# Two-layer multi-head self-attention over images, with group norm and residual

A Trainium2 kernel in raw Bass, and a series of changes to it. Each change is traced through the code, then its result is given.

The kernel runs 2 × IMAGES turns, one per layer and image, and each turn handles four head pairs in sixteen slots, two heads by eight query blocks. The tensor engine transposes softmax rows, computes scores, and fits the projections and the attention products of `schedule(p)` around them in two small PSUM banks, which `group_banks` deals out alternately. ScalarE takes the exponentials and most of the rounded HI parts, VectorE the maxima, the LO remainders and the sums, GpSimd the scaling of probabilities and further remainders, and the sync queue stages weights, stacks q and k, and loads and stores images. All five streams are ordered by semaphores used as tokens: `small_free` returns a bank, `to_act`, `to_dve` and `hi_out` pass results along, and `o_out`, `o_hi_done` and `o_split` guard the attention output `o_sum`. Each turn also normalises the next image, and the first turn drains a dummy predecessor into `y[0]`.

## The inputs

The reference program's inputs, by name, type and shape:

~~~text
x: float32 [8, 512, 32, 32]
L0_conv_gn_w: float32 [512]
L0_conv_gn_b: float32 [512]
L0_conv_qkv_w: float32 [1536, 512]
L0_conv_qkv_b: float32 [1536]
L0_conv_proj_w: float32 [512, 512]
L0_conv_proj_b: float32 [512]
L1_conv_w_qkv: float32 [512, 1536]
L1_conv_b_qkv: float32 [1536]
L1_conv_w_proj: float32 [512, 512]
L1_conv_b_proj: float32 [512]
~~~

## The kernel

This version passes the check below.

~~~python
from contextlib import ExitStack
import concourse.bass as bass
from concourse import mybir
F32 = mybir.dt.float32
F32R = mybir.dt.float32r
ALU = mybir.AluOpType
ACT = mybir.ActivationFunctionType
AX_X = mybir.AxisListType.X
P = 128
LAYERS = 2
HEADS = 8
BANK = 512
GROUPS = 32
EPS = 1e-6
HI, LO = 0, 1
SLOTS = 16
STATS_PAIR = 1
MEAN_SLOT, VAR_SLOT = 9, 15
NORM_PAIR = 2
NORM_SLOT = 6
X_SLOTS = [(2, 10, 0, 0), (2, 11, 0, 1), (2, 12, 0, 2), (2, 14, 0, 3),
           (2, 15, 1, 0), (3, 0, 1, 1), (3, 3, 1, 2), (3, 4, 1, 3)]
K_OUT_SLOT = 11
O_OUT_SLOTS = (1, 9)
ACC_OUT_SLOT = 4
SPLIT_W = {"v": (3, 4), "o": (6, 7), "q": (10, 11), "k": (14, 15)}
def head_of(u):
    return u % 2
def schedule(p):
    between, after = [None] * SLOTS, [None] * SLOTS
    for u in range(SLOTS):
        if u % 4 == 3:
            between[u] = ("pv", 0, u // 4)
        if u % 4 == 0:
            between[u] = ("pv", 1, (u // 4 - 1) % 4)
    after[0], between[1] = ("vt", 0), ("vt", 1)
    for c in range(4):
        after[2 + c] = ("proj", 1, c)
        after[10 + c] = ("proj", 0, c)
    for u, item in {2: ("q", 0), 5: ("q", 1), 6: ("v", 0), 9: ("k", 0), 10: ("k", 1), 14: ("v", 1)}.items():
        between[u] = item
    if p == STATS_PAIR:
        after[MEAN_SLOT], after[VAR_SLOT] = ("mean",), ("var",)
    return between, after
def group_banks():
    order = [(p, *item) for p in range(4) for pair in zip(*schedule(p)) for item in pair if item]
    assert len(order) % 2 == 0
    return {key: n % 2 for n, key in enumerate(order)}
Q_OUT_SLOT = 1 + schedule(0)[0].index(("q", 1))
def build(nc, x, w, b, gn, pb, y):
    IMAGES, C, T = x.shape
    KC = C // P
    PAIRS = HEADS // 2
    D = C // HEADS
    SCALE = float(D) ** -0.5
    HALF = T // 2
    NC8 = T // P
    TURNS = LAYERS * IMAGES
    assert D == 64 and KC == 4 and PAIRS == 4 and HALF == BANK and NC8 * 2 == SLOTS
    with ExitStack() as ctx:
        def sb(name, shape, dt=F32):
            return ctx.enter_context(nc.sbuf_tensor(name, shape, dt))
        def sem(name):
            return ctx.enter_context(nc.semaphore(name))
        xs = sb("xs", [P, 2, KC, T], F32R)
        raw = sb("raw", [P, KC, T])
        acc = sb("acc", [P, KC, T])
        wt = {n: sb(f"w_{n}", [P, 2, KC, P], F32R) for n in "qkvo"}
        stage = sb("w_stage", [P, KC, P])
        nat = sb("nat", [P, 2, T], F32R)
        qst = sb("q_stack", [P, 2, 2, T], F32R)
        khi = sb("k_hi", [P, 2, 2, T], F32R)
        klo = sb("k_lo", [P, 2, 2, T], F32R)
        vt = sb("v_channels", [P, T])
        vst = sb("v_pixels", [P, NC8, 4, D], F32R)
        probs = [sb(f"probs{i}", [P, T]) for i in range(4)]
        pt = [sb(f"probs_t{n}", [P, 2, NC8, 256], F32R) for n in ("hi", "lo")]
        o_half = sb("o_half", [P, 256])
        o_sum = sb("o_sum", [P, BANK])
        o_hi = sb("o_hi", [P, BANK], F32R)
        o_lo = sb("o_lo", [P, BANK], F32R)
        ident = sb("ident", [P, P])
        averager = sb("averager", [P, P])
        bias = sb("bias", [P, LAYERS * PAIRS, 3])
        gnw = sb("gnw", [P, LAYERS, KC])
        gnb = sb("gnb", [P, LAYERS, KC])
        gate = sb("gate", [P, LAYERS, 2])
        oscale = sb("oscale", [P, LAYERS])
        obias = sb("obias", [P, LAYERS, KC])
        stats = sb("stats", [P, KC, 2, 6])
        moments = sb("moments", [P, KC, 2])
        gmean = sb("gmean", [P, KC])
        cvar = sb("cvar", [P, KC])
        rstd = sb("rstd", [P, KC])
        power = sb("power", [P, KC])
        coef_a0 = sb("coef_a0", [P, KC])
        coef_a = sb("coef_a", [P, KC])
        coef_b = sb("coef_b", [P, KC])
        neg_max = sb("neg_max", [P, 2])
        row_sum = sb("row_sum", [P, 2])
        row_inv = sb("row_inv", [P, 4])
        ps_s = [ctx.enter_context(nc.psum_tensor(f"ps_scores{i}", [P, T], F32)) for i in range(2)]
        ps_t = ctx.enter_context(nc.psum_tensor("ps_transposed", [P, T], F32))
        ps_m = [ctx.enter_context(nc.psum_tensor(f"ps_small{i}", [P, BANK], F32)) for i in range(2)]
        scores_ready = sem("scores_ready")
        scores_free = sem("scores_free")
        max_ready = sem("max_ready")
        exp_done = sem("exp_done")
        inv_ready = sem("inv_ready")
        probs_ready = sem("probs_ready")
        t_ready = sem("t_ready")
        t_hi = sem("t_hi")
        t_lo = sem("t_lo")
        small_free = [sem(f"small_free{i}") for i in range(2)]
        to_act = sem("to_act")
        to_dve = sem("to_dve")
        hi_out = sem("hi_out")
        q_out = sem("q_out")
        k_out = sem("k_out")
        q_stacked = sem("q_stacked")
        k_stacked = sem("k_stacked")
        w_first = [sem(f"w_first{i}") for i in range(3)]
        stage_ready = sem("stage_ready")
        stage_used = sem("stage_used")
        wq_hi = sem("wq_hi")
        wq_lo = sem("wq_lo")
        w_hi = sem("w_hi")
        w_ready = {n: sem(f"w_ready_{n}") for n in "qkvo"}
        o_out = sem("o_out")
        o_hi_done = sem("o_hi_done")
        o_split = sem("o_split")
        acc_ready = [sem(f"acc_ready{c}") for c in range(KC)]
        acc_done = sem("acc_done")
        out_ready = sem("out_ready")
        stored = [sem(f"stored{c}") for c in range(KC)]
        raw_first = [sem(f"raw_first{c}") for c in range(KC)]
        raw_ready = sem("raw_ready")
        raw_used = sem("raw_used")
        dve_own = sem("dve_own")
        moments_ready = sem("moments_ready")
        var_ready = sem("var_ready")
        rstd_ready = sem("rstd_ready")
        coef_ready = sem("coef_ready")
        xn_ready = sem("xn_ready")
        x_hi = sem("x_hi")
        x_split = sem("x_split")
        params = sem("params")
        const_ready = sem("const_ready")
        pool_own = sem("pool_own")
        bank = group_banks()
        KINDS = "qkvo"
        def first_w(t, kind):
            at = acc[:, 2, 0:BANK] if kind == "v" else acc[:, t, KINDS.index(kind) * BANK:(KINDS.index(kind) + 1) * BANK]
            return at.rearrange("p (k m) -> p k m", k=KC)
        block = ctx.enter_context(nc.Block())
        @block.sync
        def _(sp):
            for c in range(KC):
                sp.dma_start(raw[:, c, :], x[0, c * P:(c + 1) * P, :]).then_inc(raw_first[c], 16)
            sp.dma_start(acc[:, 0, :], w[0, :, 0:2, :].rearrange("p s n -> p (s n)")).then_inc(w_first[0], 16)
            sp.dma_start(acc[:, 2, 0:BANK], w[0, :, 2, :]).then_inc(w_first[1], 16)
            sp.dma_start(bias[:], b.rearrange("t p j -> p t j")).then_inc(params, 16)
            sp.dma_start(gnw[:, 0, :], gn[0]).then_inc(params, 16)
            sp.dma_start(gnb[:, 0, :], gn[1]).then_inc(params, 16)
            sp.dma_start(obias[:], pb.rearrange("l p c -> p l c")).then_inc(params, 16)
            sp.dma_start(acc[:, 1, :], w[1, :, 0:2, :].rearrange("p s n -> p (s n)")).then_inc(w_first[2], 16)
            sp.dma_start(stage[:].rearrange("p k m -> p (k m)"), w[1, :, 2, :]).then_inc(stage_ready, 16)
            def stack_q(par):
                sp.wait_ge(q_out, 1).then_inc(q_out, -1)
                for h in range(2):
                    for part in (HI, LO):
                        sp.dma_start(qst[part * D:part * D + D, par, h, :].bitcast(F32), nat[h * D:h * D + D, part, :].bitcast(F32)).then_inc(q_stacked, 16)
            def stack_k(par):
                sp.wait_ge(k_out, 1).then_inc(k_out, -1)
                for h in range(2):
                    for dst, part in ((khi, HI), (klo, LO)):
                        for up in range(2):
                            sp.dma_start(dst[up * D:up * D + D, par, h, :].bitcast(F32), nat[h * D:h * D + D, part, :].bitcast(F32)).then_inc(k_stacked, 16)
            def stage_w(kind, t):
                sp.wait_ge(stage_used, 1).then_inc(stage_used, -1)
                sp.dma_start(stage[:].rearrange("p k m -> p (k m)"),
                             w[bass.ds(t, 1), :, KINDS.index(kind), :].rearrange("o p n -> (o p) n")).then_inc(stage_ready, 16)
            def store(c, at):
                sp.wait_ge(out_ready, 1).then_inc(out_ready, -1)
                sp.dma_start(y[bass.ds(at, 1), c * P:(c + 1) * P, :].rearrange("o p t -> (o p) t"), acc[:, c, :]).then_inc(stored[c], 16)
            def is_stored(c):
                sp.wait_ge(stored[c], 16).then_inc(stored[c], -16)
            def turn(i, layer, source, this, following, next_one):
                layer_next = (i + 1) // IMAGES % LAYERS
                for p in range(PAIRS):
                    g2 = layer * PAIRS + p + 2 if p < 2 else layer_next * PAIRS + p - 2
                    if p == 0:
                        sp.wait_ge(raw_used, 2 * KC).then_inc(raw_used, -2 * KC)
                        sp.dma_start(raw[:], following[bass.ds(next_one, 1)].rearrange("o (c p) t -> p (o c) t", p=P)).then_inc(raw_ready, 16)
                    stage_w("o", layer * PAIRS + p)
                    if p == 0:
                        store(0, i)
                    stack_q((p + 1) % 2)
                    if p == 0:
                        for c in range(1, KC):
                            store(c, i)
                            is_stored(c - 1)
                            sp.dma_start(acc[:, c - 1, :], source[bass.ds(this, 1), (c - 1) * P:c * P, :].rearrange("o p t -> (o p) t")).then_inc(acc_ready[c - 1], 16)
                    stage_w("q", g2)
                    if p == 0:
                        is_stored(KC - 1)
                        sp.dma_start(acc[:, KC - 1, :], source[bass.ds(this, 1), (KC - 1) * P:C, :].rearrange("o p t -> (o p) t")).then_inc(acc_ready[KC - 1], 16)
                    stack_k((p + 1) % 2)
                    stage_w("k", g2)
                    stage_w("v", g2)
            stack_q(0)
            stack_k(0)
            with sp.Fori(0, IMAGES - 1) as i:
                turn(i, 0, x, i, x, i + 1)
            with sp.Fori(IMAGES - 1, IMAGES) as i:
                turn(i, 0, x, i, y, i - IMAGES + 2)
            with sp.Fori(IMAGES, TURNS) as i:
                turn(i, 1, y, i - IMAGES + 1, y, (i + 1) % IMAGES + 1)
            for c in range(KC):
                store(c, TURNS)
            for c in range(KC):
                is_stored(c)
            sp.wait_ge(stage_ready, 16)
        @block.tensor
        def _(pe):
            def start_small(key):
                n = bank[key]
                pe.wait_ge(small_free[n], 1).then_inc(small_free[n], -1)
                return ps_m[n]
            def project_in(kind, key, half):
                if half == 0:
                    pe.wait_ge(w_ready[kind], 1).then_inc(w_ready[kind], -1)
                out = start_small(key)
                cols = slice(half * HALF, (half + 1) * HALF)
                terms = [(wl, xl, k) for k in range(KC) for wl, xl in ((HI, HI), (HI, LO), (LO, HI))]
                for n, (wl, xl, k) in enumerate(terms):
                    last = nc.tensor.matmul(out[:], wt[kind][:, wl, k, :], xs[:, xl, k, cols], start=n == 0, stop=n == len(terms) - 1)
                last.then_inc(to_act, 1)
            def scores(u, par):
                pe.wait_ge(scores_free, 1).then_inc(scores_free, -1)
                h, qb = head_of(u), u // 2
                for half in range(2):
                    cols = slice(half * HALF, (half + 1) * HALF)
                    for n, k in enumerate((khi, klo)):
                        last = nc.tensor.matmul(ps_s[u % 2][:, cols], qst[:, par, h, qb * P:(qb + 1) * P], k[:, par, h, cols], start=n == 0, stop=n == 1)
                last.then_inc(scores_ready, 1)
            def transposes(u):
                pe.wait_ge(probs_ready, 1).then_inc(probs_ready, -1)
                for s in range(2):
                    pe.wait_ge(t_lo, 1).then_inc(t_lo, -1)
                    for c in range(4 * s, 4 * s + 4):
                        last = nc.tensor.transpose(ps_t[:, c * P:(c + 1) * P], probs[u % 4][:, c * P:(c + 1) * P], ident[:])
                    last.then_inc(t_ready, 1)
            def attend(key, h):
                out = start_small(key)
                for c in range(NC8):
                    for part in (HI, LO):
                        last = nc.tensor.matmul(out[:, 0:256], vst[:, c, 2 * h:2 * h + 2, :].rearrange("p a d -> p (a d)"), pt[part][:, h, c, :],
                                                start=c == 0 and part == HI, stop=c == NC8 - 1 and part == LO)
                last.then_inc(to_act, 1)
            def turn_v(key, half):
                out = start_small(key)
                for c in range(4):
                    last = nc.tensor.transpose(out[:, c * P:(c + 1) * P], vt[:, (4 * half + c) * P:(4 * half + c + 1) * P], ident[:])
                last.then_inc(to_act, 1)
            def project_out(key, c):
                out = start_small(key)
                for n, (wl, o) in enumerate(((HI, o_hi), (HI, o_lo), (LO, o_hi))):
                    last = nc.tensor.matmul(out[:], wt["o"][:, wl, c, :], o[:], start=n == 0, stop=n == 2)
                last.then_inc(to_dve, 1)
            def group_mean(key):
                pe.wait_ge(moments_ready, 1).then_inc(moments_ready, -1)
                out = start_small(key)
                nc.tensor.matmul(out[:, 0:2 * KC], averager[:], moments[:].rearrange("p c s -> p (c s)"), start=True, stop=True).then_inc(to_dve, 1)
            def group_var(key):
                pe.wait_ge(moments_ready, 1).then_inc(moments_ready, -1)
                out = start_small(key)
                nc.tensor.matmul(out[:, 0:KC], averager[:], cvar[:], start=True, stop=True).then_inc(to_dve, 1)
            def read_out(key):
                pe.wait_ge(small_free[bank[key]], 1)
            def run(key):
                kind = key[1]
                if kind == "pv":
                    attend(key, key[2])
                elif kind == "vt":
                    turn_v(key, key[2])
                elif kind == "proj":
                    if key[2:] == (0, 0):
                        pe.wait_ge(w_ready["o"], 1).then_inc(w_ready["o"], -1)
                    if key[3] == 0:
                        pe.wait_ge(o_split, 1).then_inc(o_split, -1)
                    project_out(key, key[3])
                elif kind in "qkv":
                    project_in(kind, key, key[2])
                elif kind == "mean":
                    group_mean(key)
                elif kind == "var":
                    group_var(key)
            pe.wait_ge(const_ready, 3)
            group_mean((STATS_PAIR, "mean"))
            group_var((STATS_PAIR, "var"))
            for kind, out in (("q", q_out), ("k", k_out), ("v", None)):
                for half in range(2):
                    if kind == "q":
                        pe.wait_ge(x_split, KC).then_inc(x_split, -KC)
                    run((3, kind, half))
                if out is not None:
                    read_out((3, kind, 1))
                    pe.sem_inc(out, 1)
            pe.wait_ge(k_stacked, 128).then_inc(k_stacked, -128)
            for u in range(3):
                scores(u, 0)
            with pe.Fori(0, TURNS):
                for p in range(PAIRS):
                    par = p % 2
                    for u, (between, after) in enumerate(zip(*schedule(p))):
                        transposes(u)
                        if u == Q_OUT_SLOT:
                            read_out((p, "q", 1))
                            pe.sem_inc(q_out, 1)
                        if u == K_OUT_SLOT:
                            read_out((p, "k", 1))
                            pe.sem_inc(k_out, 1)
                        if u in O_OUT_SLOTS:
                            read_out((p, "pv", 1, 3 if u == O_OUT_SLOTS[0] else 1))
                            pe.sem_inc(o_out, 1)
                        if p == 0 and ACC_OUT_SLOT <= u < ACC_OUT_SLOT + KC:
                            if u == ACC_OUT_SLOT + KC - 1:
                                read_out((p, "proj", 1, KC - 1))
                            pe.sem_inc(acc_done, 1)
                        if p == PAIRS - 1 and between in (("q", 0), ("q", 1)):
                            pe.wait_ge(x_split, KC).then_inc(x_split, -KC)
                        if between:
                            run((p, *between))
                        if u + 3 == SLOTS:
                            pe.wait_ge(k_stacked, 128).then_inc(k_stacked, -128)
                        scores((u + 3) % SLOTS, par if u + 3 < SLOTS else 1 - par)
                        if after:
                            run((p, *after))
            pe.wait_ge(t_lo, 2).then_inc(t_lo, -2)
            run((0, "pv", 1, 3))
            read_out((0, "pv", 1, 3))
            pe.sem_inc(o_out, 1)
            for c in range(KC):
                run((0, "proj", 1, c))
            read_out((0, "proj", 1, 2))
            read_out((0, "proj", 1, 3))
            pe.sem_inc(acc_done, KC)
        @block.scalar
        def _(act):
            def exps(u):
                act.wait_ge(max_ready, 1).then_inc(max_ready, -1)
                nc.scalar.activation(probs[u % 4][:], ps_s[u % 2][:], ACT.Exp, bias=neg_max[:, u % 2:u % 2 + 1],
                                     accum_out=row_sum[:, u % 2:u % 2 + 1]).then_inc(exp_done, 1)
            def round_qk(p, name, half, bias_ap):
                act.wait_ge(to_act, 1).then_inc(to_act, -1)
                nc.scalar.activation(nat[:, HI, half * HALF:(half + 1) * HALF], ps_m[bank[(p, name, half)]][:], ACT.Identity, bias=bias_ap).then_inc(hi_out, 1)
            def round_v(p, half):
                act.wait_ge(to_act, 1).then_inc(to_act, -1)
                nc.scalar.activation(vst[:, 4 * half:4 * half + 4, 0:4:3, :], ps_m[bank[(p, "vt", half)]][:].rearrange("p (c h d) -> p c h d", c=4, h=2), ACT.Copy).then_inc(hi_out, 1)
            def finish(c, at):
                act.wait_ge(acc_done, 1).then_inc(acc_done, -1)
                nc.scalar.activation(acc[:, c, :], acc[:, c, :], ACT.Identity, bias=obias[:, bass.ds(at, 1), c:c + 1].rearrange("p o c -> p (o c)"),
                                     scale=oscale[:, bass.ds(at, 1)]).then_inc(out_ready, 1)
            def round_t(u):
                h, q = head_of(u), u // 2 % 2 * P
                for s in range(2):
                    act.wait_ge(t_ready, 1).then_inc(t_ready, -1)
                    nc.scalar.activation(pt[HI][:, h, 4 * s:4 * s + 4, q:q + P], ps_t[:, s * BANK:(s + 1) * BANK].rearrange("p (c q) -> p c q", q=P), ACT.Copy).then_inc(t_hi, 1)
            def run(p, item, bias_of):
                if item is None:
                    return
                kind, *where = item
                if kind == "pv":
                    far_half(p, *where)
                elif kind == "vt":
                    round_v(p, where[0])
                elif kind in ("q", "k"):
                    if (kind, *where) == ("k", 0):
                        act.wait_ge(q_stacked, 64).then_inc(q_stacked, -64)
                    round_qk(p, kind, where[0], bias_of("qk".index(kind)))
                elif kind == "v":
                    add_bias_v(p, where[0], bias_of(2))
            def add_bias_v(p, half, bias_ap):
                act.wait_ge(to_act, 1).then_inc(to_act, -1)
                n = bank[(p, "v", half)]
                nc.scalar.activation(vt[:, half * HALF:(half + 1) * HALF], ps_m[n][:], ACT.Identity, bias=bias_ap).then_inc(small_free[n], 1)
            def far_half(p, h, qt):
                act.wait_ge(to_act, 1).then_inc(to_act, -1)
                nc.scalar.activation(o_half[h * D:(h + 1) * D, :], ps_m[bank[(p, "pv", h, qt)]][(1 - h) * D:(2 - h) * D, 0:256], ACT.Copy).then_inc(hi_out, 1)
            def normalise(c):
                nc.scalar.activation(raw[:, c, :], raw[:, c, :], ACT.Identity, bias=coef_b[:, c:c + 1], scale=coef_a[:, c:c + 1]).then_inc(xn_ready, 1)
            def round_w(kind, source):
                nc.scalar.activation(wt[kind][:, HI], source, ACT.Copy, scale=SCALE if kind == "q" else 1.0).then_inc(wq_hi if kind == "q" else w_hi, 1)
            def round_staged(kind):
                act.wait_ge(stage_ready, 16).then_inc(stage_ready, -16)
                round_w(kind, stage[:])
            def round_o():
                act.wait_ge(o_out, 1).then_inc(o_out, -1)
                nc.scalar.activation(o_hi[:], o_sum[:], ACT.Copy).then_inc(o_hi_done, 1)
            act.wait_ge(w_first[0], 16)
            round_w("q", first_w(0, "q"))
            round_w("k", first_w(0, "k"))
            act.wait_ge(w_first[1], 16)
            round_w("v", first_w(0, "v"))
            act.wait_ge(coef_ready, 1).then_inc(coef_ready, -1)
            for c in range(KC):
                normalise(c)
            for kind in "qkv":
                for half in range(2):
                    run(3, (kind, half), lambda j: bias[:, 0, j:j + 1])
                if kind == "q":
                    act.wait_ge(w_first[2], 16)
                if kind != "v":
                    round_w(kind, first_w(1, kind))
            exps(0)
            exps(1)
            with act.Fori(0, TURNS) as i:
                layer = i // IMAGES
                layer_next = (i + 1) // IMAGES % LAYERS
                layer_last = (i + TURNS - 1) // IMAGES % LAYERS
                for p in range(PAIRS):
                    pair = layer * PAIRS + p + 1 if p < 3 else layer_next * PAIRS
                    def bias_of(j):
                        return bias[:, bass.ds(pair, 1), j:j + 1].rearrange("p o j -> p (o j)")
                    after_last = None
                    for u, (between, after) in enumerate(zip(*schedule(p))):
                        run(p, after_last, bias_of)
                        round_t(u)
                        exps((u + 2) % SLOTS)
                        if u in O_OUT_SLOTS:
                            round_o()
                        run(p, between, bias_of)
                        after_last = after
                        if p == 0 and ACC_OUT_SLOT <= u < ACC_OUT_SLOT + KC:
                            finish(u - ACC_OUT_SLOT, layer_last)
                        for kind, (hi_slot, _) in SPLIT_W.items():
                            if u == hi_slot:
                                round_staged(kind)
                        if p == NORM_PAIR and NORM_SLOT <= u < NORM_SLOT + KC:
                            if u == NORM_SLOT:
                                act.wait_ge(coef_ready, 1).then_inc(coef_ready, -1)
                            normalise(u - NORM_SLOT)
            far_half(0, 1, 3)
            round_o()
            for c in range(KC):
                finish(c, LAYERS - 1)
        @block.vector
        def _(dve):
            def own(instruction):
                instruction.then_inc(dve_own, 1)
                dve.wait_ge(dve_own, 1).then_inc(dve_own, -1)
            def maxima(u):
                dve.wait_ge(scores_ready, 1).then_inc(scores_ready, -1)
                nc.vector.tensor_reduce(neg_max[:, u % 2:u % 2 + 1], ps_s[u % 2][:], AX_X, ALU.max, negate=True).then_inc(max_ready, 1)
            def inverse(u):
                dve.wait_ge(exp_done, 1).then_inc(exp_done, -1)
                dve.sem_inc(scores_free, 1)
                nc.vector.reciprocal(row_inv[:, u % 4:u % 4 + 1], row_sum[:, u % 2:u % 2 + 1]).then_inc(inv_ready, 1)
            def rest_qk(p, name, half, bias_ap):
                dve.wait_ge(hi_out, 1).then_inc(hi_out, -1)
                n = bank[(p, name, half)]
                cols = slice(half * HALF, (half + 1) * HALF)
                nc.vector.scalar_tensor_tensor(out=nat[:, LO, cols], in0=ps_m[n][:], scalar=bias_ap, in1=nat[:, HI, cols].bitcast(F32),
                                               op0=ALU.add, op1=ALU.subtract).then_inc(small_free[n], 1)
            def sum_halves(p, h, qt):
                dve.wait_ge(hi_out, 1).then_inc(hi_out, -1)
                n = bank[(p, "pv", h, qt)]
                rows = slice(h * D, (h + 1) * D)
                nc.vector.tensor_tensor(o_sum[rows, (qt % 2) * 256:(qt % 2 + 1) * 256], ps_m[n][rows, 0:256], o_half[rows, :], ALU.add).then_inc(small_free[n], 1)
            def add_projection(p, half, c):
                dve.wait_ge(to_dve, 1).then_inc(to_dve, -1)
                n = bank[(p, "proj", half, c)]
                cols = slice(half * HALF, (half + 1) * HALF)
                nc.vector.tensor_tensor(acc[:, c, cols], ps_m[n][:], acc[:, c, cols], ALU.add).then_inc(small_free[n], 1)
            def channel_stats(n):
                c, half = n // 2, n % 2
                nc.vector.bn_stats(stats[:, c, half, :], raw[:, c, half * HALF:(half + 1) * HALF]).then_inc(dve_own, 1)
            def channel_moments():
                dve.wait_ge(dve_own, 2 * KC).then_inc(dve_own, -2 * KC)
                for c in range(KC):
                    last = nc.vector.bn_aggr(moments[:, c, :], stats[:, c])
                last.then_inc(moments_ready, 1)
            def last_step():
                dve.wait_ge(dve_own, 1).then_inc(dve_own, -1)
            def group_mean():
                dve.wait_ge(to_dve, 1).then_inc(to_dve, -1)
                n = bank[(STATS_PAIR, "mean")]
                own(nc.vector.tensor_copy(gmean[:], ps_m[n][:, 0:2 * KC].rearrange("p (c s) -> p c s", s=2)[:, :, 0]))
                dve.sem_inc(small_free[n], 1)
            def deviation():
                nc.vector.tensor_tensor(cvar[:], moments[:, :, 0], gmean[:], ALU.subtract).then_inc(dve_own, 1)
            def deviation_squared():
                last_step()
                nc.vector.tensor_tensor(cvar[:], cvar[:], cvar[:], ALU.mult).then_inc(dve_own, 1)
            def channel_variance():
                last_step()
                nc.vector.tensor_tensor(cvar[:], cvar[:], moments[:, :, 1], ALU.add).then_inc(moments_ready, 1)
            def group_variance():
                dve.wait_ge(to_dve, 1).then_inc(to_dve, -1)
                n = bank[(STATS_PAIR, "var")]
                own(nc.vector.tensor_scalar(rstd[:], ps_m[n][:, 0:KC], EPS, None, ALU.add))
                dve.sem_inc(small_free[n], 1)
                dve.sem_inc(var_ready, 1)
            def coef_1(at):
                dve.wait_ge(rstd_ready, 1).then_inc(rstd_ready, -1)
                nc.vector.tensor_tensor(coef_a0[:], rstd[:], gnw[:, bass.ds(at, 1), :].rearrange("p o c -> p (o c)"), ALU.mult).then_inc(dve_own, 1)
            def coef_2(at):
                last_step()
                nc.vector.tensor_tensor(coef_b[:], gmean[:], coef_a0[:], ALU.mult).then_inc(dve_own, 1)
            def coef_3(at):
                last_step()
                nc.vector.tensor_tensor(coef_b[:], gnb[:, bass.ds(at, 1), :].rearrange("p o c -> p (o c)"), coef_b[:], ALU.subtract).then_inc(dve_own, 1)
            def coef_4(at):
                last_step()
                nc.vector.tensor_scalar(coef_b[:], coef_b[:], gate[:, bass.ds(at, 1), 0:1].rearrange("p o c -> p (o c)"), None, ALU.mult).then_inc(dve_own, 1)
            def coef_5(at):
                last_step()
                nc.vector.tensor_scalar(coef_a[:], coef_a0[:], gate[:, bass.ds(at, 1), 0:1].rearrange("p o c -> p (o c)"),
                                        gate[:, bass.ds(at, 1), 1:2].rearrange("p o c -> p (o c)"), ALU.mult, ALU.add).then_inc(coef_ready, 1)
            def round_x(half, c):
                cols = slice(half * HALF, (half + 1) * HALF)
                nc.vector.tensor_copy(xs[:, HI, c, cols], raw[:, c, cols]).then_inc(x_hi, 1)
            def rest_wq(source):
                dve.wait_ge(wq_hi, 1).then_inc(wq_hi, -1)
                nc.vector.scalar_tensor_tensor(out=wt["q"][:, LO], in0=source, scalar=SCALE, in1=wt["q"][:, HI].bitcast(F32),
                                               op0=ALU.mult, op1=ALU.subtract).then_inc(wq_lo, 1)
            def pass_wq():
                dve.wait_ge(wq_lo, 1).then_inc(wq_lo, -1)
                dve.sem_inc(w_ready["q"], 1)
            def rest_v(p, half):
                dve.wait_ge(hi_out, 1).then_inc(hi_out, -1)
                n = bank[(p, "vt", half)]
                nc.vector.tensor_tensor(vst[:, 4 * half:4 * half + 4, 1:3, :], ps_m[n][:].rearrange("p (c h d) -> p c h d", c=4, h=2),
                                        vst[:, 4 * half:4 * half + 4, 0:4:3, :].bitcast(F32), ALU.subtract).then_inc(small_free[n], 1)
            def rest_t(u):
                h, q = head_of(u), u // 2 % 2 * P
                for s in range(2):
                    dve.wait_ge(t_hi, 1).then_inc(t_hi, -1)
                    nc.vector.tensor_tensor(pt[LO][:, h, 4 * s:4 * s + 4, q:q + P], ps_t[:, s * BANK:(s + 1) * BANK].rearrange("p (c q) -> p c q", q=P),
                                            pt[HI][:, h, 4 * s:4 * s + 4, q:q + P].bitcast(F32), ALU.subtract).then_inc(t_lo, 1)
            def run(p, item, bias_of):
                if item is None:
                    return
                kind, *where = item
                if kind == "pv":
                    sum_halves(p, *where)
                elif kind == "vt":
                    rest_v(p, where[0])
                elif kind in ("q", "k"):
                    rest_qk(p, kind, where[0], bias_of("qk".index(kind)))
                elif kind == "proj":
                    half, c = where
                    if p == 0 and half == 0:
                        dve.wait_ge(acc_ready[c], 16).then_inc(acc_ready[c], -16)
                    add_projection(p, half, c)
            nc.vector.memset(vst[:].rearrange("p c a d -> p (c a d)").bitcast(F32), 0.0)
            nc.vector.memset(acc[:, 2, BANK:], 0.0)
            nc.vector.memset(acc[:, 3, :], 0.0)
            nc.vector.memset(o_sum[:], 0.0)
            nc.vector.memset(gate[:, 0, 0:1], 1.0)
            nc.vector.memset(gate[:, 0, 1:2], 0.0)
            nc.vector.memset(gate[:, 1, 0:1], 0.0)
            nc.vector.memset(gate[:, 1, 1:2], 1.0)
            nc.vector.memset(gnw[:, 1, :], 0.0)
            nc.vector.memset(gnb[:, 1, :], 0.0)
            nc.vector.memset(oscale[:, 0:1], 2.0 ** -0.5)
            own(nc.vector.memset(oscale[:, 1:2], 1.0))
            dve.wait_ge(params, 64)
            own(nc.vector.tensor_scalar(bias[:, :, 0], bias[:, :, 0], SCALE, None, ALU.mult))
            own(nc.vector.tensor_scalar(obias[:, 0, :], obias[:, 0, :], oscale[:, 0:1], None, ALU.mult))
            for n in range(2):
                dve.sem_inc(small_free[n], 1)
            dve.sem_inc(scores_free, 2)
            dve.sem_inc(t_lo, 2)
            rest_wq(first_w(0, "q"))
            pass_wq()
            for c in range(KC):
                dve.wait_ge(raw_first[c], 16)
                channel_stats(2 * c)
                channel_stats(2 * c + 1)
            channel_moments()
            group_mean()
            deviation()
            deviation_squared()
            channel_variance()
            group_variance()
            for step in (coef_1, coef_2, coef_3, coef_4, coef_5):
                step(0)
            dve.wait_ge(xn_ready, KC).then_inc(xn_ready, -KC)
            for half in range(2):
                for c in range(KC):
                    round_x(half, c)
            for kind in "qk":
                for half in range(2):
                    run(3, (kind, half), lambda j: bias[:, 0, j:j + 1])
                if kind == "q":
                    rest_wq(first_w(1, "q"))
                    pass_wq()
            maxima(0)
            maxima(1)
            inverse(0)
            inverse(1)
            with dve.Fori(0, TURNS) as i:
                layer = i // IMAGES
                layer_next = (i + 1) // IMAGES % LAYERS
                for p in range(PAIRS):
                    pair = layer * PAIRS + p + 1 if p < 3 else layer_next * PAIRS
                    def bias_of(j):
                        return bias[:, bass.ds(pair, 1), j:j + 1].rearrange("p o j -> p (o j)")
                    after_last = None
                    for u, (between, after) in enumerate(zip(*schedule(p))):
                        maxima((u + 2) % SLOTS)
                        run(p, after_last, bias_of)
                        rest_t(u)
                        inverse((u + 2) % SLOTS)
                        run(p, between, bias_of)
                        after_last = after
                        if u == SPLIT_W["q"][1]:
                            rest_wq(stage[:])
                        if u == SPLIT_W["q"][1] + 1:
                            pass_wq()
                            dve.sem_inc(stage_used, 1)
                        if p == STATS_PAIR and u < 2 * KC:
                            if u == 0:
                                dve.wait_ge(raw_ready, 16).then_inc(raw_ready, -16)
                            channel_stats(u)
                        if p == STATS_PAIR and u == 2 * KC:
                            channel_moments()
                        if p == STATS_PAIR and MEAN_SLOT < u <= MEAN_SLOT + 4:
                            (group_mean, deviation, deviation_squared, channel_variance)[u - MEAN_SLOT - 1]()
                        if p == NORM_PAIR and u == 0:
                            group_variance()
                        if p == NORM_PAIR and 0 < u < NORM_SLOT:
                            (coef_1, coef_2, coef_3, coef_4, coef_5)[u - 1](layer_next)
                        for *at, half, c in X_SLOTS:
                            if at == [p, u]:
                                if half == 0:
                                    dve.wait_ge(xn_ready, 1).then_inc(xn_ready, -1)
                                round_x(half, c)
            sum_halves(0, 1, 3)
            for c in range(KC):
                add_projection(0, 1, c)
        @block.gpsimd
        def _(pool):
            def own(instruction):
                instruction.then_inc(pool_own, 1)
                pool.wait_ge(pool_own, 1).then_inc(pool_own, -1)
            def scale_probs(u):
                pool.wait_ge(inv_ready, 1).then_inc(inv_ready, -1)
                nc.gpsimd.tensor_tensor(probs[u % 4][:], probs[u % 4][:], row_inv[:, u % 4:u % 4 + 1].to_broadcast([P, T]), ALU.mult).then_inc(probs_ready, 1)
            def rest_o():
                pool.wait_ge(o_hi_done, 1).then_inc(o_hi_done, -1)
                nc.gpsimd.tensor_tensor(o_lo[:], o_sum[:], o_hi[:].bitcast(F32), ALU.subtract).then_inc(o_split, 1)
            def rest_x(half, c):
                pool.wait_ge(x_hi, 1).then_inc(x_hi, -1)
                cols = slice(half * HALF, (half + 1) * HALF)
                own(nc.gpsimd.tensor_tensor(xs[:, LO, c, cols], raw[:, c, cols], xs[:, HI, c, cols].bitcast(F32), ALU.subtract))
                pool.sem_inc(x_split, 1)
                pool.sem_inc(raw_used, 1)
            def rest_w(kind, source):
                pool.wait_ge(w_hi, 1).then_inc(w_hi, -1)
                own(nc.gpsimd.tensor_tensor(wt[kind][:, LO], source, wt[kind][:, HI].bitcast(F32), ALU.subtract))
                pool.sem_inc(w_ready[kind], 1)
            def inverse_root():
                pool.wait_ge(var_ready, 1).then_inc(var_ready, -1)
                nc.gpsimd.tensor_tensor(rstd[:], rstd[:], power[:], ALU.pow).then_inc(rstd_ready, 1)
            own(nc.gpsimd.memset(ident[:], 0.0))
            nc.gpsimd.affine_select(out=ident[:], in_=ident[:], compare_op=ALU.not_equal, fill=1.0, base=0,
                                    pattern=[[-1, P]], channel_multiplier=1).then_inc(const_ready, 1)
            per_group = C // GROUPS
            own(nc.gpsimd.memset(averager[:], 1.0 / per_group))
            by_group = averager[:].rearrange("p (g m) -> p g m", m=per_group)
            own(nc.gpsimd.affine_select(out=by_group, in_=by_group, compare_op=ALU.is_ge, fill=0.0, base=0,
                                        pattern=[[-per_group, P // per_group], [0, per_group]], channel_multiplier=1))
            nc.gpsimd.affine_select(out=by_group, in_=by_group, compare_op=ALU.is_ge, fill=0.0, base=per_group - 1,
                                    pattern=[[per_group, P // per_group], [0, per_group]], channel_multiplier=-1).then_inc(const_ready, 1)
            nc.gpsimd.memset(power[:], -0.5)
            nc.gpsimd.memset(wt["o"][:].rearrange("p a k m -> p (a k m)").bitcast(F32), 0.0)
            nc.gpsimd.memset(pt[HI][:, 1].rearrange("p c q -> p (c q)").bitcast(F32), 0.0)
            own(nc.gpsimd.memset(pt[LO][:, 1].rearrange("p c q -> p (c q)").bitcast(F32), 0.0))
            pool.sem_inc(const_ready, 1)
            for kind in "kv":
                rest_w(kind, first_w(0, kind))
            inverse_root()
            for half in range(2):
                for c in range(KC):
                    rest_x(half, c)
            rest_w("k", first_w(1, "k"))
            scale_probs(0)
            scale_probs(1)
            with pool.Fori(0, TURNS):
                for p in range(PAIRS):
                    for u in range(SLOTS):
                        scale_probs((u + 2) % SLOTS)
                        if u in O_OUT_SLOTS:
                            rest_o()
                        for kind in "kvo":
                            if u == SPLIT_W[kind][1]:
                                rest_w(kind, stage[:])
                                pool.sem_inc(stage_used, 1)
                        if p == NORM_PAIR and u == 0:
                            inverse_root()
                        for *at, half, c in X_SLOTS:
                            if at == [p, u]:
                                rest_x(half, c)
            rest_o()
def kernel(x, L0_conv_gn_w, L0_conv_gn_b, L0_conv_qkv_w, L0_conv_qkv_b, L0_conv_proj_w, L0_conv_proj_b,
           L1_conv_w_qkv, L1_conv_b_qkv, L1_conv_w_proj, L1_conv_b_proj):
    import numpy as np
    import concourse.bacc as bacc
    from concourse.bass_utils import run_bass_kernel_spmd
    B, C, H, W = x.shape
    pairs, d = HEADS // 2, C // HEADS
    def lay_in(w_in, w_out):
        q = np.asarray(w_in).reshape(C // P, P, pairs, 2, 3, d).transpose(2, 1, 4, 0, 3, 5).reshape(pairs, P, 3, C)
        o = np.asarray(w_out).reshape(pairs, P, 1, C)
        return np.concatenate([q, o], 2)
    def lay_bias(v):
        return np.asarray(v).reshape(pairs, 2, 3, d).transpose(0, 1, 3, 2).reshape(pairs, P, 3)
    def lay_channels(v):
        return np.asarray(v).reshape(C // P, P).T
    arrays = {
        "x": np.asarray(x).reshape(B, C, H * W),
        "w": np.concatenate([lay_in(np.asarray(L0_conv_qkv_w).T, np.asarray(L0_conv_proj_w).T), lay_in(L1_conv_w_qkv, L1_conv_w_proj)]),
        "b": np.concatenate([lay_bias(L0_conv_qkv_b), lay_bias(L1_conv_b_qkv)]),
        "gn": np.stack([lay_channels(L0_conv_gn_w), lay_channels(L0_conv_gn_b)]),
        "pb": np.stack([lay_channels(L0_conv_proj_b), lay_channels(L1_conv_b_proj)]),
    }
    arrays = {k: np.ascontiguousarray(a) for k, a in arrays.items()}
    nc = bacc.Bacc("TRN2", target_bir_lowering=False, num_devices=1)
    aps = [nc.dram_tensor(n, a.shape, mybir.dt.from_np(a.dtype), kind="ExternalInput").ap() for n, a in arrays.items()]
    y = nc.dram_tensor("y", (2 * B + 1, C, H * W), F32, kind="ExternalOutput").ap()
    build(nc, *aps, y)
    r = run_bass_kernel_spmd(nc, [arrays], core_ids=[0])
    return r.results[0]["y"][B + 1:].reshape(B, C, H, W)
~~~

## The check

Each version is built for the chip and then run in the instruction-level simulator with its race detector on. The run must end, and the outputs must be finite and agree with the reference within bounds. A version can fail by a data race (a PSUM bank conflict among them), a semaphore race, a deadlock, NaN or inf, wrong values, a read of memory that it has not written, or a refusal by the build. The simulator fills memory that was never written with NaN and refuses most reads of bytes that still belong to an earlier tile.

## Change 1, to the kernel above

~~~diff
--- before.py
+++ after.py
@@ -296,7 +296,7 @@
                     group_mean(key)
                 elif kind == "var":
                     group_var(key)
-            pe.wait_ge(const_ready, 3)
+            pe.wait_ge(const_ready, 2)
             group_mean((STATS_PAIR, "mean"))
             group_var((STATS_PAIR, "var"))
             for kind, out in (("q", q_out), ("k", k_out), ("v", None)):
~~~

The tensor engine now starts once const_ready reaches 2 instead of 3, so it no longer waits there for the gpsimd memsets of power, wt["o"] and pt. Two things are to be checked: whether const_ready at 2 means that both ident and averager are complete, and whether another semaphore chain orders the memsets of wt["o"] and pt before the first attend and project_out read them.

`const_ready` is raised by the `affine_select` that finishes `ident`, by the last `affine_select` on `by_group`, a view of `averager`, and by `pool.sem_inc(const_ready, 1)`. The first two increments are attached to the engine instructions, so they fire on completion. The third stands behind `own(...)` on the memset of `pt[LO][:, 1]`, which is queued after both selects. The Trainium skill's "GPSIMD Engine Reference" has an instruction complete only when all eight cores are done, and each core works in order, so the third increment cannot replace the second. A count of 2 means that `ident` and `averager` are complete.

The memsets of `power`, `wt["o"]` and `pt[HI][:, 1]` precede that same `own(...)`. Only after its wait does the pool reach `rest_w("k", ...)` and `pool.sem_inc(w_ready[kind], 1)`. The tensor engine takes `w_ready["k"]` in `project_in` for `(3, "k", 0)`, before its loop. Its first `attend` is `("pv", 1, 3)` in slot 0 and its first `project_out` follows slot 2. Both reads stand behind all the memsets.

Verdict: it passes the check.

Result: the version passed the check.

## Change 2, to the kernel above

~~~diff
--- before.py
+++ after.py
@@ -14,8 +14,10 @@
 EPS = 1e-6
 HI, LO = 0, 1
 SLOTS = 16
+STATS_SLOTS = (5, 6, 7, 8, 9, 10, 14, 15)
 STATS_PAIR = 1
-MEAN_SLOT, VAR_SLOT = 9, 15
+MOMENTS_SLOT = 4
+MEAN_SLOT, VAR_SLOT = 6, 14
 NORM_PAIR = 2
 NORM_SLOT = 6
 X_SLOTS = [(2, 10, 0, 0), (2, 11, 0, 1), (2, 12, 0, 2), (2, 14, 0, 3),
@@ -37,7 +39,7 @@
     for c in range(4):
         after[2 + c] = ("proj", 1, c)
         after[10 + c] = ("proj", 0, c)
-    for u, item in {2: ("q", 0), 5: ("q", 1), 6: ("v", 0), 9: ("k", 0), 10: ("k", 1), 14: ("v", 1)}.items():
+    for u, item in {2: ("q", 0), 5: ("v", 0), 6: ("q", 1), 9: ("k", 0), 10: ("k", 1), 14: ("v", 1)}.items():
         between[u] = item
     if p == STATS_PAIR:
         after[MEAN_SLOT], after[VAR_SLOT] = ("mean",), ("var",)
@@ -223,9 +225,11 @@
             sp.wait_ge(stage_ready, 16)
         @block.tensor
         def _(pe):
+            taken_by = [None, None]
             def start_small(key):
                 n = bank[key]
                 pe.wait_ge(small_free[n], 1).then_inc(small_free[n], -1)
+                taken_by[n] = key
                 return ps_m[n]
             def project_in(kind, key, half):
                 if half == 0:
@@ -277,7 +281,8 @@
                 out = start_small(key)
                 nc.tensor.matmul(out[:, 0:KC], averager[:], cvar[:], start=True, stop=True).then_inc(to_dve, 1)
             def read_out(key):
-                pe.wait_ge(small_free[bank[key]], 1)
+                if taken_by[bank[key]] == key:
+                    pe.wait_ge(small_free[bank[key]], 1)
             def run(key):
                 kind = key[1]
                 if kind == "pv":
@@ -425,11 +430,11 @@
                         return bias[:, bass.ds(pair, 1), j:j + 1].rearrange("p o j -> p (o j)")
                     after_last = None
                     for u, (between, after) in enumerate(zip(*schedule(p))):
+                        if u - 1 in O_OUT_SLOTS:
+                            round_o()
                         run(p, after_last, bias_of)
                         round_t(u)
                         exps((u + 2) % SLOTS)
-                        if u in O_OUT_SLOTS:
-                            round_o()
                         run(p, between, bias_of)
                         after_last = after
                         if p == 0 and ACC_OUT_SLOT <= u < ACC_OUT_SLOT + KC:
@@ -610,9 +615,13 @@
                         return bias[:, bass.ds(pair, 1), j:j + 1].rearrange("p o j -> p (o j)")
                     after_last = None
                     for u, (between, after) in enumerate(zip(*schedule(p))):
+                        if p == STATS_PAIR and u == MEAN_SLOT + 1:
+                            group_mean()
+                        if p == STATS_PAIR and u == VAR_SLOT + 1:
+                            group_variance()
                         maxima((u + 2) % SLOTS)
+                        rest_t(u)
                         run(p, after_last, bias_of)
-                        rest_t(u)
                         inverse((u + 2) % SLOTS)
                         run(p, between, bias_of)
                         after_last = after
@@ -621,16 +630,14 @@
                         if u == SPLIT_W["q"][1] + 1:
                             pass_wq()
                             dve.sem_inc(stage_used, 1)
-                        if p == STATS_PAIR and u < 2 * KC:
-                            if u == 0:
+                        if p == 0 and u in STATS_SLOTS:
+                            if u == STATS_SLOTS[0]:
                                 dve.wait_ge(raw_ready, 16).then_inc(raw_ready, -16)
-                            channel_stats(u)
-                        if p == STATS_PAIR and u == 2 * KC:
+                            channel_stats(STATS_SLOTS.index(u))
+                        if p == STATS_PAIR and u == MOMENTS_SLOT:
                             channel_moments()
-                        if p == STATS_PAIR and MEAN_SLOT < u <= MEAN_SLOT + 4:
-                            (group_mean, deviation, deviation_squared, channel_variance)[u - MEAN_SLOT - 1]()
-                        if p == NORM_PAIR and u == 0:
-                            group_variance()
+                        if p == STATS_PAIR and MEAN_SLOT + 1 < u <= MEAN_SLOT + 4:
+                            (deviation, deviation_squared, channel_variance)[u - MEAN_SLOT - 2]()
                         if p == NORM_PAIR and 0 < u < NORM_SLOT:
                             (coef_1, coef_2, coef_3, coef_4, coef_5)[u - 1](layer_next)
                         for *at, half, c in X_SLOTS:
@@ -692,18 +699,19 @@
             with pool.Fori(0, TURNS):
                 for p in range(PAIRS):
                     for u in range(SLOTS):
-                        scale_probs((u + 2) % SLOTS)
-                        if u in O_OUT_SLOTS:
+                        if u - 1 in O_OUT_SLOTS:
                             rest_o()
                         for kind in "kvo":
                             if u == SPLIT_W[kind][1]:
                                 rest_w(kind, stage[:])
                                 pool.sem_inc(stage_used, 1)
+                        for n in range(len(X_SLOTS)):
+                            x_pair, x_slot, half, c = X_SLOTS[n]
+                            if (p, u) == (x_pair + (x_slot + 1) // SLOTS, (x_slot + 1) % SLOTS):
+                                rest_x(half, c)
+                        scale_probs((u + 2) % SLOTS)
                         if p == NORM_PAIR and u == 0:
                             inverse_root()
-                        for *at, half, c in X_SLOTS:
-                            if at == [p, u]:
-                                rest_x(half, c)
             rest_o()
 def kernel(x, L0_conv_gn_w, L0_conv_gn_b, L0_conv_qkv_w, L0_conv_qkv_b, L0_conv_proj_w, L0_conv_proj_b,
            L1_conv_w_qkv, L1_conv_b_qkv, L1_conv_w_proj, L1_conv_b_proj):
~~~

The change moves the statistics earlier, swaps ("q", 1) with ("v", 0), makes read_out conditional on taken_by, and reorders work inside the scalar, vector and gpsimd slots. Two things are to be checked: whether read_out skips its wait only when a later start_small has already waited for that release, and whether rest_t before run and the moved group_mean and group_variance leave no circular wait.

`taken_by[n]` changes only in `start_small`, after its wait on `small_free[n]`. A bank has one token, returned by the reader of its last key, so another key in `taken_by[n]` means that a later start took that release. This occurs after the loop: `("proj", 1, 0)` to `("proj", 1, 3)` of pair 0 all use bank 0, so `read_out((0, "proj", 1, 2))` is skipped, and c = 3 has already waited for c = 2.

`rest_t(u)` waits for `round_t(u)` and so for `transposes(u)`, the first work of tensor slot u, which needs `rest_t(u - 1)` and `scale_probs(u)` of slot u − 2. Ahead of `round_t`, ScalarE has `round_o` in slots 2 and 10 and `("vt", 0)` in slot 1, all fed by the preceding tensor slot.

`group_mean` in slot 7 needs `("mean",)`, issued after slot 6 on bank 0, which vector slot 6 freed from `("proj", 1, 3)`; its moments date from slot 4. `group_variance` in slot 15 needs `("var",)` of slot 14, on bank 0 freed from `("proj", 0, 3)` in vector slot 14. Every wait points backwards, so no circle closes.

Verdict: it passes the check.

Result: the version passed the check.

## Change 3, on top of change 2

~~~diff
--- before.py
+++ after.py
@@ -225,11 +225,9 @@
             sp.wait_ge(stage_ready, 16)
         @block.tensor
         def _(pe):
-            taken_by = [None, None]
             def start_small(key):
                 n = bank[key]
                 pe.wait_ge(small_free[n], 1).then_inc(small_free[n], -1)
-                taken_by[n] = key
                 return ps_m[n]
             def project_in(kind, key, half):
                 if half == 0:
@@ -281,8 +279,7 @@
                 out = start_small(key)
                 nc.tensor.matmul(out[:, 0:KC], averager[:], cvar[:], start=True, stop=True).then_inc(to_dve, 1)
             def read_out(key):
-                if taken_by[bank[key]] == key:
-                    pe.wait_ge(small_free[bank[key]], 1)
+                pe.wait_ge(small_free[bank[key]], 1)
             def run(key):
                 kind = key[1]
                 if kind == "pv":
@@ -337,6 +334,10 @@
                             pe.wait_ge(x_split, KC).then_inc(x_split, -KC)
                         if between:
                             run((p, *between))
+                        if u in O_OUT_SLOTS:
+                            if u == O_OUT_SLOTS[1]:
+                                read_out((p, "pv", 1, 1))
+                            pe.sem_inc(o_out, 1)
                         if u + 3 == SLOTS:
                             pe.wait_ge(k_stacked, 128).then_inc(k_stacked, -128)
                         scores((u + 3) % SLOTS, par if u + 3 < SLOTS else 1 - par)
@@ -620,8 +621,8 @@
                         if p == STATS_PAIR and u == VAR_SLOT + 1:
                             group_variance()
                         maxima((u + 2) % SLOTS)
+                        run(p, after_last, bias_of)
                         rest_t(u)
-                        run(p, after_last, bias_of)
                         inverse((u + 2) % SLOTS)
                         run(p, between, bias_of)
                         after_last = after
~~~

The change removes taken_by so that read_out always waits, adds an o_out increment after the between item, and puts run(p, after_last, bias_of) back before rest_t. Two things are to be checked: whether every read_out names a bank that no later key has taken, and whether o_out rises exactly once for each round_o, after its o_sum half is complete.

In pair 0 `("q", 1)` has bank 1 and is read out in slot 7, before `("pv", 1, 1)` takes that bank. In slot 9 `("k", 0)` takes bank 0, so the repeated `read_out((p, "pv", 1, 1))` still finds bank 1 free; in pair 1 the two banks are exchanged. After the loop `("proj", 1, 3)` has taken the bank of `("proj", 1, 2)`, and its own release ends both waits. No `read_out` hangs.

`o_out` now rises twice in slot 1 and twice in slot 9, four times per pair against two `round_o` calls. Inside the loop the reads stay ordered: `round_o` in slots 2 and 10 follows `exps` of slots 1 and 9, whose `max_ready` comes from `maxima` issued after `sum_halves` of slots 0 and 8.

After the loop `round_o` takes a left-over token. VectorE work ordered before it reaches `maxima(1)` and, through `pe.wait_ge(t_lo, 2)` and `to_act`, `rest_t(15)`. In vector slot 15 `sum_halves` for `(3, "pv", 0, 3)` comes after both and writes `o_sum` from column 256. `round_o` reads those columns unordered: a data race.

Verdict: it fails with a data race.

Result: the version failed with a data race.

~~~text
RaceCondition: Single-core race (core 0)
READ(o_sum) without proper synchronization with prior op WRITE(o_sum) which is DVE instruction #6102, but this READ is only synchronized with DVE instructions through #6100.
Prior Instruction I-4584 : DVE TensorTensor out=[dt.float32@o_sum_set+256:[[512, 64], [1, 256]]] in=[dt.float32@ps_small1_set:[[512, 64], [1, 256]], dt.float32@o_half_set:[[256, 64], [1, 256]]] op=AluOpType.add  update:S[small_free1]++1
Current Instruction I-3561 : ACT Activation out=[dt.float32r@o_hi_set:[[512, 128], [1, 512]]] in=[dt.float32@o_sum_set:[[512, 128], [1, 512]], 0, 1, 0] func=ActivationFunctionType.Copy  update:S[o_hi_done]++1
~~~

## Change 4, on top of change 2

~~~diff
--- before.py
+++ after.py
@@ -39,7 +39,7 @@
     for c in range(4):
         after[2 + c] = ("proj", 1, c)
         after[10 + c] = ("proj", 0, c)
-    for u, item in {2: ("q", 0), 5: ("v", 0), 6: ("q", 1), 9: ("k", 0), 10: ("k", 1), 14: ("v", 1)}.items():
+    for u, item in {2: ("q", 0), 5: ("q", 1), 6: ("v", 0), 9: ("k", 0), 10: ("k", 1), 14: ("v", 1)}.items():
         between[u] = item
     if p == STATS_PAIR:
         after[MEAN_SLOT], after[VAR_SLOT] = ("mean",), ("var",)
@@ -225,11 +225,9 @@
             sp.wait_ge(stage_ready, 16)
         @block.tensor
         def _(pe):
-            taken_by = [None, None]
             def start_small(key):
                 n = bank[key]
                 pe.wait_ge(small_free[n], 1).then_inc(small_free[n], -1)
-                taken_by[n] = key
                 return ps_m[n]
             def project_in(kind, key, half):
                 if half == 0:
@@ -281,8 +279,7 @@
                 out = start_small(key)
                 nc.tensor.matmul(out[:, 0:KC], averager[:], cvar[:], start=True, stop=True).then_inc(to_dve, 1)
             def read_out(key):
-                if taken_by[bank[key]] == key:
-                    pe.wait_ge(small_free[bank[key]], 1)
+                pe.wait_ge(small_free[bank[key]], 1)
             def run(key):
                 kind = key[1]
                 if kind == "pv":
@@ -326,9 +323,6 @@
                         if u == K_OUT_SLOT:
                             read_out((p, "k", 1))
                             pe.sem_inc(k_out, 1)
-                        if u in O_OUT_SLOTS:
-                            read_out((p, "pv", 1, 3 if u == O_OUT_SLOTS[0] else 1))
-                            pe.sem_inc(o_out, 1)
                         if p == 0 and ACC_OUT_SLOT <= u < ACC_OUT_SLOT + KC:
                             if u == ACC_OUT_SLOT + KC - 1:
                                 read_out((p, "proj", 1, KC - 1))
@@ -337,6 +331,10 @@
                             pe.wait_ge(x_split, KC).then_inc(x_split, -KC)
                         if between:
                             run((p, *between))
+                        if u in O_OUT_SLOTS:
+                            if u == O_OUT_SLOTS[1]:
+                                read_out((p, "pv", 1, 1))
+                            pe.sem_inc(o_out, 1)
                         if u + 3 == SLOTS:
                             pe.wait_ge(k_stacked, 128).then_inc(k_stacked, -128)
                         scores((u + 3) % SLOTS, par if u + 3 < SLOTS else 1 - par)
@@ -620,8 +618,8 @@
                         if p == STATS_PAIR and u == VAR_SLOT + 1:
                             group_variance()
                         maxima((u + 2) % SLOTS)
+                        run(p, after_last, bias_of)
                         rest_t(u)
-                        run(p, after_last, bias_of)
                         inverse((u + 2) % SLOTS)
                         run(p, between, bias_of)
                         after_last = after
~~~

The change restores the q/v slot order, makes read_out unconditional, moves the o_out increment after the between item, and puts run(p, after_last, bias_of) before rest_t. Two things are to be checked: whether at slot 1 the start_small of ("vt", 1) covers the release of ("pv", 1, 3) before o_out rises, and whether every read_out names a bank that no later key has taken.

Every pair starts at an even index of `group_banks` (0, 24, 50, 74), so `("pv", 1, 3)` has bank 0, `("vt", 0)` bank 1 and `("vt", 1)` bank 0. In slot 1, `start_small` for `("vt", 1)` waits for the token that `sum_halves` returned for `("pv", 1, 3)`, and `pe.sem_inc(o_out, 1)` follows it in program order. That is one increment in slot 1 and one in slot 9, against `round_o` in slots 2 and 10. The `o_split` waits stand after slots 2 and 10, behind both.

In slot 9 `read_out((p, "pv", 1, 1))` follows `("k", 0)`, which has the other bank in every pair; `("k", 1)` takes the bank in slot 10. `Q_OUT_SLOT` is 6, where `("q", 1)` is read out before `("v", 0)` takes bank 1. `("k", 1)` is read out in slot 11 ahead of `("pv", 0, 2)`, and `("proj", 1, 3)` in slot 7 ahead of `("pv", 0, 1)`. After the loop `("proj", 1, 2)` shares bank 0 with `("proj", 1, 3)`, whose release satisfies both waits. Each wait meets a token that returns.

Verdict: it passes the check.

Result: the version passed the check.
